# A change to a kernel

A Trainium2 kernel in Tile for eight cores. Each change is traced through the code before it is run; then its result is given, and at the end why.

## The inputs

From the reference program:

~~~python
kernel_name = 'mk_pixart_seq_d1_seqx_r2_deb1ea'
~~~

The reference program's inputs, by name, type and shape, before any split over the cores:

~~~text
x: bfloat16 [16, 512, 512]
ctx_1024: bfloat16 [16, 120, 512]
cond_1024: bfloat16 [16, 512]
L0_xcond_Wq: bfloat16 [512, 512]
L0_xcond_bq: bfloat16 [512]
L0_xcond_Wkv: bfloat16 [512, 1024]
L0_xcond_bkv: bfloat16 [1024]
L0_xcond_Wp: bfloat16 [512, 512]
L0_xcond_bp: bfloat16 [512]
L0_xcond_Wss_q: bfloat16 [512, 1024]
L0_xcond_bss_q: bfloat16 [1024]
L0_xcond_Wss_kv: bfloat16 [512, 1024]
L0_xcond_bss_kv: bfloat16 [1024]
~~~

## The kernel

This version passes the check below.

~~~python
import math
from concourse import act_sets, mybir
from concourse.masks import make_identity
from concourse.replica_groups import get_cc_xor_peer_info
BF = mybir.dt.bfloat16
F32 = mybir.dt.float32
ET = mybir.EngineType
AF = mybir.ActivationFunctionType
OP = mybir.AluOpType
P = 128
NB = 2
S = 120
GROUPS = [list(range(8))]
W8 = ("core_a", "core_b", "hbm")
TANH_SET = [s.name for s in act_sets.SETS].index("exp_and_others")
LNEXP_SET = [s.name for s in act_sets.SETS].index("natural_log_exp_and_others")
def input_shard_spec():
    return {
        "x": (W8, None, None),
        "ctx_1024": (W8, None, None),
        "L0_xcond_Wss_q": (None, W8),
        "L0_xcond_bss_q": (W8,),
        "L0_xcond_Wss_kv": (None, W8),
        "L0_xcond_bss_kv": (W8,),
    }
class Plan:
    def __init__(self, bufs):
        self.bufs = bufs
        self.tasks = {}
    def add(self, name, engs, fn, deps=(), at=0.0, slot=None, uses=(), due=None):
        assert name not in self.tasks, name
        self.tasks[name] = dict(engs=engs, fn=fn, deps=list(deps) + [n.split(".")[0] for n in uses], at=at, slot=slot, uses=list(uses), due=due)
    def run(self, free):
        done = set()
        for item in ORDER.split():
            name, eng = item.split(":")
            task = self.tasks[name]
            assert eng in task["engs"] and done.issuperset(task["deps"]), item
            task["fn"](eng)
            done.add(name)
        assert len(done) == len(self.tasks), set(self.tasks) - done
ORDER = """
ct:p th:a lnset:a sct:v ss:p bn01:v w0:p w1:p bnc0:a ssm:v bn00:v xch:g w3:p late:q w4:p bnc1:v rsc0:a w5:p
rs00:a xnc0:v bias:p w6:p rsc1:a biasv:v xn00:v ctp0:p rs01:a xnc1:v modt:p w8:p xn01:v xt00:p mod:v cm0:v w7:p
xm00:a ctp1:p xt10:p bn11:v w2:p kp0:p cm1:a xm10:v bn10:v w9:p qp00:p ke0:v rs1:a bn20:v qp10:p qe00:v xn11:v
s0:p xn10:v vp0:p qe10:v e0:a xb2:g bn21:v xt21:p xt20:p ve0:v xb0:g kp1:p xm21:v xm20:a bn30:v xb5:g s1:p
rs2:a pv0:p ke1:v e1:a xb1:g qp20:p xn21:v bn31:v qp21:p xb4:g xn20:v r0:a qe20:v xb3:g xt30:p qe21:v rs3:a
ot0:v xm30:a s2:p xb6:g xn30:v xt31:p xn31:v e2:a pv1:p xm31:v xb7:g y0:p qp31:p r1:a yt0:v s3:p qe31:v qp30:p
e3:a ot1:v xt41:p qe30:v pv2:p xm41:v xt40:p s4:p r2:a xm40:v vp1:p e4:a y1:p ot2:v ve1:v pv3:p yt1:v qp41:p
r3:a s5:p y2:p ot3:v e5:a qe41:v pv4:p yt2:v qp40:p r4:a y3:p qe40:v s6:p ot4:v yt3:v e6:a pv5:p y4:p r5:a s7:p
yt4:v e7:a ot5:v pv6:p y5:p r6:a yt5:v ot6:v pv7:p y6:p r7:a yt6:v ot7:v y7:p yt7:v
"""
def kernel(tc, ins, outs):
    nc = tc.nc
    out = outs[0]
    x, ctx, cond = ins["x"], ins["ctx_1024"], ins["cond_1024"]
    Wq, bq = ins["L0_xcond_Wq"], ins["L0_xcond_bq"]
    Wkv, bkv = ins["L0_xcond_Wkv"], ins["L0_xcond_bkv"]
    Wp, bp = ins["L0_xcond_Wp"], ins["L0_xcond_bp"]
    Wsq, bsq = ins["L0_xcond_Wss_q"], ins["L0_xcond_bss_q"]
    Wsk, bsk = ins["L0_xcond_Wss_kv"], ins["L0_xcond_bss_kv"]
    isq = 1.0 / math.sqrt(32.0)
    def act_set(i):
        nc.scalar.add_instruction(mybir.InstLoadActFuncSet(name=nc.get_next_instruction_name(), act_func_set_id=i, ins=[], outs=[]))
    with (
        tc.sbuf_pool(name="w", bufs=1) as wp,
        tc.sbuf_pool(name="wk", bufs=2) as wk,
        tc.psum_pool(name="ps", bufs=2) as ps,
        tc.psum_pool(name="pso", bufs=1) as pso,
        tc.psum_pool(name="pss", bufs=1) as pss,
        tc.manual_schedule(engines={ET.PE, ET.DVE, ET.Activation, ET.Pool, ET.SP}),
    ):
        act_set(TANH_SET)
        idn = wp.tile([P, P], BF, name="idn")
        make_identity(nc, idn[:])
        eps = wp.tile([P, 1], F32, name="eps")
        nc.vector.memset(eps[:], 1e-5)
        ones = wp.tile([S, 32], BF, name="ones")
        nc.vector.memset(ones[:], 1.0)
        c_sb = wp.tile([16, 512], BF, name="c_sb")
        nc.sync.dma_start(out=c_sb[:], in_=cond[:, :])
        wss = wp.tile([P, 2, 4, P], BF, name="wss")
        nc.sync.dma_start(out=wss[:, 0, :, :], in_=Wsq.rearrange("(p k) f -> p k f", k=4))
        nc.sync.dma_start(out=wss[:, 1, :, :], in_=Wsk.rearrange("(p k) f -> p k f", k=4))
        x_sb = [[wp.tile([P, 2, 512], BF, name=f"x_sb{b}{h}") for h in range(2)] for b in range(NB)]
        def load_x(b, h):
            nc.sync.dma_start(out=x_sb[b][h][:], in_=x[b].rearrange("(p j) c -> p j c", j=4)[:, 2 * h:2 * h + 2, :])
        load_x(0, 0)
        bss = wp.tile([16, 256], BF, name="bss")
        nc.gpsimd.dma_start(out=bss[:, 0:128], in_=bsq[:].partition_broadcast(16))
        nc.gpsimd.dma_start(out=bss[:, 128:256], in_=bsk[:].partition_broadcast(16))
        ctx_sb = wp.tile([S, NB, 512], BF, name="ctx_sb")
        nc.sync.dma_start(out=ctx_sb[:], in_=ctx.rearrange("b s c -> s b c"))
        wkv = wp.tile([P, 4, 1024], BF, name="wkv")
        nc.sync.dma_start(out=wkv[:, :, 0:512], in_=Wkv.rearrange("(k p) f -> p k f", p=P)[:, :, 0:512])
        bqk = wp.tile([8, P], BF, name="bqk")
        nc.sync.dma_start(out=bqk[0:4, :], in_=bq.rearrange("(m p) -> m p", p=P))
        nc.sync.dma_start(out=bqk[4:8, :], in_=bkv[0:512].rearrange("(m p) -> m p", p=P))
        wq = wp.tile([P, 4, 512], BF, name="wq")
        bv_bc = wp.tile([S, 512], BF, name="bv_bc")
        wpj = wp.tile([P, 4, 512], BF, name="wpj")
        bp_bc = wp.tile([P, 512], BF, name="bp_bc")
        def late_loads(e):
            nc.sync.dma_start(out=wq[:], in_=Wq.rearrange("(k p) f -> p k f", p=P))
            load_x(0, 1)
            nc.sync.dma_start(out=wkv[:, :, 512:1024], in_=Wkv.rearrange("(k p) f -> p k f", p=P)[:, :, 512:1024])
            nc.sync.dma_start(out=bv_bc[:], in_=bkv[512:1024].partition_broadcast(S))
            load_x(1, 0)
            load_x(1, 1)
            nc.sync.dma_start(out=wpj[:], in_=Wp.rearrange("(k p) f -> p k f", p=P))
            nc.sync.dma_start(out=bp_bc[:], in_=bp[:].partition_broadcast(P))
        AT = dict(c=10.8, wss=11.9, x00=12.7, bss=12.6, ctx=13.4, wk=15.0, bqk=15.2, wq=17.0, x01=17.9, wv=19.5, bv=19.9, x10=20.7, x11=21.5, wp=23.1, bp=23.5)
        th = wp.tile([P, 4, 16], F32, name="th")
        sct = wp.tile([P, 4, 16], BF, name="sct")
        ssm = wp.tile([16, 256], BF, name="ssm")
        ssr = wp.tile([16, NB, P], BF, name="ssr")
        mod = wp.tile([P, NB, 16], F32, name="mod")
        bqk_sb = wp.tile([P, 8], F32, name="bqk_sb")
        ev = [wp.tile([P, 8, 512], BF, name=f"ev{u}") for u in range(8)]
        cn = wp.tile([S, NB, 512], BF, name="cn")
        cT = wp.tile([P, 4, NB, S], BF, name="cT")
        kT = wp.tile([P, 4, NB, S], BF, name="kT")
        v_sb = [wp.tile([S, 512], BF, name=f"v_sb{b}") for b in range(NB)]
        hT = [wp.tile([P, 4, 512], BF, name=f"hT{b}") for b in range(NB)]
        qT = [wp.tile([P, 4, 512], BF, name=f"qT{b}") for b in range(NB)]
        guard = wp.tile([P, 8, 2], F32, name="guard")
        nmc = wp.tile([S, 1], F32, name="nmc")
        sqc = wp.tile([S, 1], F32, name="sqc")
        stc = wp.tile([S, 6], F32, name="stc")
        mvc = wp.tile([S, 2], F32, name="mvc")
        lvc = wp.tile([S, NB], F32, name="lvc")
        rsc = wp.tile([S, NB], F32, name="rsc")
        T = {}
        plan = Plan({"g": 2, "o": 1, "d": 1, "s": 1})
        add = plan.add
        def bank(tag, shape, dt, name):
            return (ps if tag == "g" else pso).tile(shape, dt, name=name, tag=tag)
        def f(e):
            T["ct"] = bank("g", [P, 4, 16], BF, "ct_ps")
            for k in range(4):
                nc.tensor.transpose(T["ct"][:, k, :], c_sb[:].rearrange("b (p k) -> b k p", k=4)[:, k, :], idn[0:16, 0:16])
        add("ct", {"p": 0.2}, f, at=AT["c"], slot="g")
        def f(e):
            nc.scalar.activation(out=th[:], in_=T["ct"][:], func=AF.Tanh, scale=0.5)
            act_set(LNEXP_SET)
        add("th", {"a": 0.2}, f, uses=["ct"])
        add("sct", {"v": 0.14}, lambda e: nc.vector.scalar_tensor_tensor(out=sct[:], in0=th[:], scalar=1.0, in1=T["ct"][:], op0=OP.add, op1=OP.mult), deps=["th"], uses=["ct"])
        add("lnset", {"a": 1.3}, lambda e: None, deps=["th"])
        def f(e):
            T["ss"] = bank("g", [16, 2, P], F32, "ss_ps")
            for k in range(4):
                nc.tensor.matmul(T["ss"][:], lhsT=sct[:, k, :], rhs=wss[:, :, k, :], start=(k == 0), stop=(k == 3))
        add("ss", {"p": 0.9}, f, deps=["sct"], at=AT["wss"], slot="g")
        def f(e):
            nc.vector.scalar_tensor_tensor(out=ssm[:], in0=T["ss"][:].rearrange("b t c -> b (t c)"), scalar=0.5, in1=bss[:], op0=OP.mult, op1=OP.add)
            nc.vector.tensor_copy(out=wq[0:16, 0, 0:2], in_=ssm[:, 0:2])
        add("ssm", {"v": 0.4}, f, uses=["ss"], at=AT["bss"])
        add("late", {"q": 1.0}, late_loads, deps=["ssm"])
        def f(e):
            with tc.collective(replica_groups=GROUPS, shared_outs=[ssr[:]], sems=1) as cc:
                n = cc.remote_dma_broadcast_einops(ssr[:], ssm[:], remote_sem=cc.sems[0], rearrange="R (S b) (t c) -> S (R t) b c", sizes={"t": 2, "b": 2})
                cc.wait_inc(cc.sems[0], n, acquire=[ssr[:]])
        add("xch", {"g": 2.1}, f, deps=["ssm"])
        def f(e):
            T["bias"] = bank("d", [P, 8], BF, "bias_ps")
            nc.tensor.transpose(T["bias"][:], bqk[:], idn[0:8, 0:8])
        add("bias", {"p": 0.15}, f, at=AT["bqk"], slot="d")
        add("biasv", {"v": 0.08}, lambda e: nc.vector.tensor_copy(out=bqk_sb[:], in_=T["bias"][:]), uses=["bias"])
        def f(e):
            T["mod"] = bank("d", [P, NB, 16], BF, "mod_ps")
            for b in range(NB):
                nc.tensor.transpose(T["mod"][:, b, :], ssr[:, b, :], idn[0:16, 0:16])
        add("modt", {"p": 0.2}, f, deps=["xch"], slot="d")
        def f(e):
            nc.vector.tensor_scalar(out=mod[:, :, 0:8], in0=T["mod"][:, :, 0:8], scalar1=1.0, scalar2=None, op0=OP.add)
            nc.vector.tensor_copy(out=mod[:, :, 8:16], in_=T["mod"][:, :, 8:16])
        add("mod", {"v": 0.2}, f, uses=["modt"])
        xn = [wp.tile([P, 2, 512], BF, name=f"xn{i}") for i in range(4)]
        srcs = {"c0": (ctx_sb[:, 0, :], S, cn[:, 0, :]), "c1": (ctx_sb[:, 1, :], S, cn[:, 1, :])}
        for i in range(4):
            for j in range(2):
                srcs[f"{i}{j}"] = (x_sb[i // 2][i % 2][:, j, :], P, xn[i][:, j, :])
        def moments(group, eng, members, at):
            mv = wp.tile([P, len(members), 2], F32, name=f"mv_{group}")
            lv = wp.tile([P, 2, len(members)], F32, name=f"lv_{group}")
            if any(srcs[m][1] < P for m in members):
                nc.vector.memset(mv[:], 1.0)
            for g, m in enumerate(members):
                src, n, dst = srcs[m]
                if eng == "v":
                    sm = wp.tile([P, 6], F32, name=f"sm_{m}")
                    def f(e, src=src, n=n, sm=sm, g=g):
                        nc.vector.bn_stats(out=sm[0:n, :], in_=src)
                        nc.vector.bn_aggr(out=mv[0:n, g, :], in_=sm[0:n, :])
                    add(f"bn{m}", {"v": 0.75}, f, at=at[g])
                else:
                    def f(e, src=src, n=n, g=g):
                        j1 = wk.tile([P, 512], BF, name="junk")
                        nc.scalar.activation(out=j1[0:n, :], in_=src, func=AF.Identity, scale=-1.0 / 512, accum_out=mv[0:n, g, 0:1])
                        j2 = wk.tile([P, 512], BF, name="junk")
                        nc.scalar.activation(out=j2[0:n, :], in_=src, func=AF.Square, bias=mv[0:n, g, 0:1], accum_out=mv[0:n, g, 1:2])
                    add(f"bn{m}", {"a": 1.35}, f, at=at[g], deps=["lnset"])
            def f(e):
                nc.scalar.activation(out=lv[:, 0, :], in_=mv[:, :, 1], func=AF.Ln, bias=eps[:], scale=1.0 if eng == "v" else 1.0 / 512)
                nc.scalar.activation(out=lv[:, 1, :], in_=lv[:, 0, :], func=AF.Exp, scale=-0.5)
            add(f"rs{group}", {"a": 0.45}, f, deps=[f"bn{m}" for m in members] + ["lnset"])
            for g, m in enumerate(members):
                src, n, dst = srcs[m]
                add(f"xn{m}", {"v": 0.33}, lambda e, src=src, n=n, dst=dst, g=g: nc.vector.tensor_scalar(out=dst, in0=src, scalar1=mv[0:n, g, 0:1], scalar2=lv[0:n, 1, g:g + 1], op0=OP.subtract if eng == "v" else OP.add, op1=OP.mult), deps=[f"rs{group}"])
        moments("c0", "a", ["c0"], [AT["ctx"]])
        moments("00", "v", ["00"], [AT["x00"]])
        moments("01", "v", ["01"], [AT["x00"]])
        moments("c1", "v", ["c1"], [AT["ctx"]])
        for i in range(1, 4):
            moments(str(i), "v", [f"{i}0", f"{i}1"], [AT[f"x{i // 2}{i % 2}"]] * 2)
        def modulate(e, out_, in_, b, k, t):
            s_, b_ = mod[:, b, 2 * k + t:2 * k + t + 1], mod[:, b, 8 + 2 * k + t:8 + 2 * k + t + 1]
            if e == "a":
                nc.scalar.activation(out=out_, in_=in_, func=AF.Identity, scale=s_, bias=b_)
            else:
                nc.vector.tensor_scalar(out=out_, in0=in_, scalar1=s_, scalar2=b_, op0=OP.mult, op1=OP.add)
        for b in range(NB):
            def f(e, b=b):
                T["ctp", b] = bank("g", [P, 4, P], BF, "ctp")
                for k in range(4):
                    nc.tensor.transpose(T["ctp", b][:, k, 0:S], cn[:, b, k * P:(k + 1) * P], idn[0:S, 0:S])
            add(f"ctp{b}", {"p": 0.35}, f, deps=[f"xnc{b}"], slot="g")
            def f(e, b=b):
                for k in range(4):
                    modulate(e, cT[:, k, b, :], T["ctp", b][:, k, 0:S], b, k, 1)
            add(f"cm{b}", {"a": 1.36, "v": 1.0}, f, deps=["mod"], uses=[f"ctp{b}"])
        CHUNKS = [(0,), (1,), (2, 3), (4, 5), (6, 7)]
        for i, us in enumerate(CHUNKS):
            b, n = us[0] // 4, len(us)
            q0 = us[0] % 4 * P
            for kk in range(n):
                tag = "od"[(i + kk) % 2] if i < 3 else "g"
                kn = 4 // n
                def f(e, i=i, us=us, kk=kk, tag=tag, n=n, kn=kn, b=b):
                    T["xt", i, kk] = bank(tag, [P, kn, n, P], BF, "xtp")
                    for j, u in enumerate(us):
                        for k in range(kn):
                            c = (kn * kk + k) * P
                            nc.tensor.transpose(T["xt", i, kk][:, k, j, :], xn[u // 2][:, u % 2, c:c + P], idn[:])
                add(f"xt{i}{kk}", {"p": 0.3}, f, deps=[f"xn{u // 2}{u % 2}" for u in us], slot=tag)
                def f(e, i=i, kk=kk, b=b, n=n, kn=kn, q0=q0):
                    for k in range(kn):
                        modulate(e, hT[b][:, kn * kk + k, q0:q0 + n * P], T["xt", i, kk][:, k, :, :].rearrange("p j q -> p (j q)"), b, kn * kk + k, 0)
                add(f"xm{i}{kk}", {"a": 0.91, "v": 0.64} if n == 2 else {"a": 1.4, "v": 0.85}, f, deps=["mod"], uses=[f"xt{i}{kk}"])
        def evac_bias(e, out_, in_, col):
            if e == "v":
                nc.vector.tensor_tensor(out=out_, in0=in_, in1=bqk_sb[:, col:col + in_.shape[1]].unsqueeze(2).to_broadcast([P, in_.shape[1], in_.shape[2]]), op=OP.add)
            else:
                for i in range(in_.shape[1]):
                    nc.scalar.activation(out=out_[:, i, :], in_=in_[:, i, :], func=AF.Identity, bias=bqk_sb[:, col + i:col + i + 1])
        for b in range(NB):
            def f(e, b=b):
                T["kp", b] = bank("g", [P, 4, S], F32, "kp")
                for m in range(4):
                    for k in range(4):
                        nc.tensor.matmul(T["kp", b][:, m, :], lhsT=wkv[:, k, m * P:(m + 1) * P], rhs=cT[:, k, b, :], start=(k == 0), stop=(k == 3))
            add(f"kp{b}", {"p": 1.05}, f, deps=[f"cm{b}"], at=AT["wk"], slot="g")
            add(f"ke{b}", {"v": 0.57, "a": 1.35}, lambda e, b=b: evac_bias(e, kT[:, :, b, :], T["kp", b][:], 4), deps=["biasv"], uses=[f"kp{b}"])
        for b in range(NB):
            def f(e, b=b):
                T["vp", b] = bank("g", [S, 512], F32, "vp")
                for k in range(4):
                    nc.tensor.matmul(T["vp", b][:], lhsT=cT[:, k, b, :], rhs=wkv[:, k, 512:1024], start=(k == 0), stop=(k == 3))
            add(f"vp{b}", {"p": 1.05}, f, deps=[f"cm{b}"], at=AT["wv"], slot="g")
            add(f"ve{b}", {"v": 0.6}, lambda e, b=b: nc.vector.tensor_tensor(out=v_sb[b][:], in0=T["vp", b][:], in1=bv_bc[:], op=OP.add), uses=[f"vp{b}"], at=AT["bv"])
        for i, us in enumerate(CHUNKS):
            b, n = us[0] // 4, len(us)
            q0 = us[0] % 4 * P
            for mm in range(n):
                mn = 4 // n
                def f(e, i=i, b=b, mm=mm, n=n, mn=mn, q0=q0):
                    T["qp", i, mm] = bank("g", [P, mn, n * P], F32, "qp")
                    for mi in range(mn):
                        m = mn * mm + mi
                        for k in range(4):
                            nc.tensor.matmul(T["qp", i, mm][:, mi, :], lhsT=wq[:, k, m * P:(m + 1) * P], rhs=hT[b][:, k, q0:q0 + n * P], start=(k == 0), stop=(k == 3))
                add(f"qp{i}{mm}", {"p": 1.08}, f, deps=[f"xm{i}{kk}" for kk in range(n)], at=AT["wq"], slot="g")
                add(f"qe{i}{mm}", {"v": 0.6, "a": 0.9 if n == 2 else 1.35}, lambda e, i=i, b=b, mm=mm, n=n, mn=mn, q0=q0: evac_bias(e, qT[b][:, mn * mm:mn * mm + mn, q0:q0 + n * P], T["qp", i, mm][:], mn * mm), deps=["biasv"], uses=[f"qp{i}{mm}"])
        def warm(name, at, slot_of=None):
            def f(e):
                if "warm" not in T:
                    T["warm"] = pss.tile([P, 4, 4, P], F32, name="sp")
                nc.tensor.matmul(T["warm"][:, 0, :, :].rearrange("p m q -> p (m q)"), lhsT=idn[:], rhs=wss[:, 0, :, :].rearrange("p k f -> p (k f)"), start=True, stop=True)
            add(name, {"p": 0.43}, f, at=at, deps=["ss"] if name == "w0" else ["w0"], slot="s" if name == "w0" else None, uses=[] if name == "w0" else ["w0"])
        WARM = 10
        for w in range(WARM):
            warm(f"w{w}", 12.9 + 0.43 * w)
        pr = [wp.tile([S, 4, 4, P], BF, name=f"pr{u}") for u in range(8)]
        for u in range(8):
            b = u // 4
            q0 = u % 4 * P
            i = [i for i, us in enumerate(CHUNKS) if u in us][0]
            def f(e, u=u, b=b, q0=q0):
                T["sp", u] = pss.tile([P, 4, 4, P], F32, name="sp")
                for m in range(4):
                    for j in range(4):
                        nc.tensor.matmul(T["sp", u][0:S, j, m, :], lhsT=kT[32 * j:32 * j + 32, m, b, :], rhs=qT[b][32 * j:32 * j + 32, m, q0:q0 + P], start=True, stop=True)
            add(f"s{u}", {"p": 0.45}, f, deps=[f"ke{b}"] + [f"qe{i}{mm}" for mm in range(len(CHUNKS[i]))], slot="s")
            add(f"e{u}", {"a": 1.76}, lambda e, u=u: nc.scalar.activation(out=pr[u][:], in_=T["sp", u][0:S], func=AF.Exp, scale=isq), uses=[f"s{u}"])
        xb, yt = {}, {}
        for u in range(8):
            b, j = u // 4, u % 4
            xb[u] = wp.tile([P, 512], F32, name=f"xb{u}")
            yt[u] = wp.tile([P, 512], BF, name=f"yt{u}")
            add(f"xb{u}", {"g": 1.15}, lambda e, u=u, b=b, j=j: nc.gpsimd.tensor_tensor(out=xb[u][:], in0=x_sb[b][j // 2][:, j % 2, :], in1=bp_bc[:], op=OP.add), at=AT["bp"], deps=["xch"])
            def f(e, u=u, b=b):
                T["d", u] = bank("d", [P, 4, P], F32, "dp")
                T["o", u] = bank("o", [P, 4, P], F32, "op")
                for m in range(4):
                    for j in range(4):
                        nc.tensor.matmul(T["d", u][32 * j:32 * j + 32, m, :], lhsT=ones[:], rhs=pr[u][:, j, m, :], start=True, stop=True)
                for m in range(4):
                    for j in range(4):
                        nc.tensor.matmul(T["o", u][32 * j:32 * j + 32, m, :], lhsT=v_sb[b][:, 128 * m + 32 * j:128 * m + 32 * j + 32], rhs=pr[u][:, j, m, :], start=True, stop=True)
            add(f"pv{u}", {"p": 0.65}, f, deps=[f"e{u}", f"ve{b}"], slot="d+o")
            def f(e, u=u):
                T["ld", u] = wk.tile([P, 4, P], F32, name="ld")
                nc.scalar.activation(out=T["ld", u][:], in_=T["d", u][:], func=AF.Ln, accum_out=guard[:, u, 0:1])
                T["rd", u] = wk.tile([P, 4, P], F32, name="rd")
                nc.scalar.activation(out=T["rd", u][:], in_=T["ld", u][:], func=AF.Exp, scale=-1.0, accum_out=guard[:, u, 1:2])
            add(f"r{u}", {"a": 1.22}, f, uses=[f"pv{u}.d"])
            def f(e, u=u):
                T["oT", u] = wk.tile([P, 4, P], BF, name="oT")
                nc.vector.tensor_tensor(out=T["oT", u][:], in0=T["o", u][:], in1=T["rd", u][:], op=OP.mult)
            add(f"ot{u}", {"v": 0.6}, f, deps=[f"r{u}"], uses=[f"pv{u}.o"])
            def f(e, u=u):
                T["y", u] = bank("g", [P, 512], F32, "yp")
                for k in range(4):
                    nc.tensor.matmul(T["y", u][:], lhsT=T["oT", u][:, k, :], rhs=wpj[:, k, :], start=(k == 0), stop=(k == 3))
            add(f"y{u}", {"p": 1.05}, f, deps=[f"ot{u}"], at=AT["wp"], slot="g")
            add(f"yt{u}", {"v": 0.6}, lambda e, u=u: nc.vector.tensor_tensor(out=yt[u][:], in0=T["y", u][:], in1=xb[u][:], op=OP.add), deps=[f"xb{u}"], uses=[f"y{u}"], due=3.0 * (7 - u))
        plan.run({"p": 8.6, "a": 10.3, "v": 8.9, "g": 11.0, "q": 12.0, "w": 0.0})
        with tc.collective(replica_groups=GROUPS, shared_outs=[e[:] for e in ev], sems=8) as cc:
            for arm in tc.SwitchCoreId([ET.Pool, ET.SP], n=128):
                rank = arm.logical % 8
                if rank != 0:
                    info = get_cc_xor_peer_info(arm.logical, rank)
                    for u in range(8):
                        cc.remote_dma(ev[u][:, rank, :], yt[u][:], remote_sem=cc.sems[u], pid=info.peer_pid, routing_id=info.peer_routing_id, dma_engine_mask=info.peer_dma_mask)
                else:
                    cc.wait_entry_barrier(synchronizes=[])
                    tot = sum(get_cc_xor_peer_info(arm.logical, r).peer_dma_mask.bit_count() for r in range(1, 8))
                    for u in range(8):
                        b, j = u // 4, u % 4
                        ov = out.rearrange("(r b) (p j) c -> b j p r c", b=2, j=4)[b, j]
                        nc.sync.dma_start(out=ov[:, 0, :], in_=yt[u][:])
                        cc.wait_inc(cc.sems[u], tot, acquire=[ev[u][:]])
                        nc.sync.dma_start(out=ov[:, 1:8, :], in_=ev[u][:, 1:8, :])
~~~

## The check

Each version is built for the chip and then run in the instruction-level simulator with its race detector on. The run must end, and the outputs must be finite and agree with the reference within bounds. A version can fail by a data race, a semaphore race, a deadlock, NaN or inf, wrong values, a read of memory that it has not written, or a refusal by the build. The simulator fills memory that was never written with NaN and refuses most reads of bytes that still belong to an earlier tile. Tile gives a tile its slot at its first write; tiles of one tag take their slots in the order in which the code first writes them, while other ready work may be reordered; a deadlock over slots is found when the kernel is built. The race detector takes semaphore waits and drains, with what follows from them, as order. Queue order serves between TensorE's matmuls and transposes, except in the row-tile case below; on another engine it does not order a compute instruction's write after an earlier compute instruction's read, whatever the distance. It also counts as data races, when nothing orders them, two engines on one PSUM bank and 32-partition quadrant, reads included; two matmuls from different row tiles of one tiling mode into one bank and quadrant; and two Pool instructions in which different Q7 cores both read or both write the same 16 partitions, the cores being counted from each operand's start partition. A wait on an engine's compute instruction covers its earlier compute instructions. Most reads of SBUF or PSUM bytes last written under another tensor's name are refused, padding included.

## Change 1, to the kernel above

~~~diff
--- before.py
+++ after.py
@@ -7,6 +7,9 @@
 ET = mybir.EngineType
 AF = mybir.ActivationFunctionType
 OP = mybir.AluOpType
+AX = mybir.AxisListType
+I32 = mybir.dt.int32
+LIMIT = 1e25
 P = 128
 NB = 2
 S = 120
@@ -77,6 +80,8 @@
         nc.vector.memset(eps[:], 1e-5)
         ones = wp.tile([S, 32], BF, name="ones")
         nc.vector.memset(ones[:], 1.0)
+        ones_f = wp.tile([P, 16], F32, name="ones_f")
+        nc.vector.memset(ones_f[:], 1.0)
         c_sb = wp.tile([16, 512], BF, name="c_sb")
         nc.sync.dma_start(out=c_sb[:], in_=cond[:, :])
         wss = wp.tile([P, 2, 4, P], BF, name="wss")
@@ -123,7 +128,8 @@
         v_sb = [wp.tile([S, 512], BF, name=f"v_sb{b}") for b in range(NB)]
         hT = [wp.tile([P, 4, 512], BF, name=f"hT{b}") for b in range(NB)]
         qT = [wp.tile([P, 4, 512], BF, name=f"qT{b}") for b in range(NB)]
-        guard = wp.tile([P, 8, 2], F32, name="guard")
+        guard = wp.tile([P, 2, 8], F32, name="guard")
+        nc.vector.memset(guard[:], 0.0)
         nmc = wp.tile([S, 1], F32, name="nmc")
         sqc = wp.tile([S, 1], F32, name="sqc")
         stc = wp.tile([S, 6], F32, name="stc")
@@ -301,7 +307,7 @@
                     for j in range(4):
                         nc.tensor.matmul(T["sp", u][0:S, j, m, :], lhsT=kT[32 * j:32 * j + 32, m, b, :], rhs=qT[b][32 * j:32 * j + 32, m, q0:q0 + P], start=True, stop=True)
             add(f"s{u}", {"p": 0.45}, f, deps=[f"ke{b}"] + [f"qe{i}{mm}" for mm in range(len(CHUNKS[i]))], slot="s")
-            add(f"e{u}", {"a": 1.76}, lambda e, u=u: nc.scalar.activation(out=pr[u][:], in_=T["sp", u][0:S], func=AF.Exp, scale=isq), uses=[f"s{u}"])
+            add(f"e{u}", {"a": 1.76}, lambda e, u=u: nc.scalar.activation(out=pr[u][:], in_=T["sp", u][0:S], func=AF.Exp, scale=isq, accum_out=guard[0:S, 1, u:u + 1]), uses=[f"s{u}"])
         xb, yt = {}, {}
         for u in range(8):
             b, j = u // 4, u % 4
@@ -320,9 +326,9 @@
             add(f"pv{u}", {"p": 0.65}, f, deps=[f"e{u}", f"ve{b}"], slot="d+o")
             def f(e, u=u):
                 T["ld", u] = wk.tile([P, 4, P], F32, name="ld")
-                nc.scalar.activation(out=T["ld", u][:], in_=T["d", u][:], func=AF.Ln, accum_out=guard[:, u, 0:1])
+                nc.scalar.activation(out=T["ld", u][:], in_=T["d", u][:], func=AF.Ln)
                 T["rd", u] = wk.tile([P, 4, P], F32, name="rd")
-                nc.scalar.activation(out=T["rd", u][:], in_=T["ld", u][:], func=AF.Exp, scale=-1.0, accum_out=guard[:, u, 1:2])
+                nc.scalar.activation(out=T["rd", u][:], in_=T["ld", u][:], func=AF.Exp, scale=-1.0, accum_out=guard[:, 0, u:u + 1])
             add(f"r{u}", {"a": 1.22}, f, uses=[f"pv{u}.d"])
             def f(e, u=u):
                 T["oT", u] = wk.tile([P, 4, P], BF, name="oT")
@@ -335,19 +341,75 @@
             add(f"y{u}", {"p": 1.05}, f, deps=[f"ot{u}"], at=AT["wp"], slot="g")
             add(f"yt{u}", {"v": 0.6}, lambda e, u=u: nc.vector.tensor_tensor(out=yt[u][:], in0=T["y", u][:], in1=xb[u][:], op=OP.add), deps=[f"xb{u}"], uses=[f"y{u}"], due=3.0 * (7 - u))
         plan.run({"p": 8.6, "a": 10.3, "v": 8.9, "g": 11.0, "q": 12.0, "w": 0.0})
-        with tc.collective(replica_groups=GROUPS, shared_outs=[e[:] for e in ev], sems=8) as cc:
+        fine = wp.tile([P, 16], F32, name="fine")
+        nc.vector.tensor_scalar(out=fine[:], in0=guard[:].rearrange("p a u -> p (a u)"), scalar1=LIMIT, scalar2=None, op0=OP.is_lt)
+        count = wp.tile([P, 1], F32, name="count")
+        nc.vector.tensor_reduce(out=count[:], in_=fine[:], axis=AX.X, op=OP.add)
+        total = pso.tile([16, 16], F32, name="total", tag="d")
+        nc.tensor.matmul(total[:], lhsT=ones_f[:, 0:16], rhs=count[:].to_broadcast([P, 16]), start=True, stop=True)
+        flag = wp.tile([16, 16], BF, name="flag")
+        nc.vector.tensor_scalar(out=flag[:], in0=total[:], scalar1=P * 16 - 0.5, scalar2=None, op0=OP.is_lt)
+        flags = wp.tile([16, 8, 16], BF, name="flags")
+        def gather(cc, sems, src, dst):
             for arm in tc.SwitchCoreId([ET.Pool, ET.SP], n=128):
                 rank = arm.logical % 8
                 if rank != 0:
                     info = get_cc_xor_peer_info(arm.logical, rank)
                     for u in range(8):
-                        cc.remote_dma(ev[u][:, rank, :], yt[u][:], remote_sem=cc.sems[u], pid=info.peer_pid, routing_id=info.peer_routing_id, dma_engine_mask=info.peer_dma_mask)
+                        cc.remote_dma(dst[u][:, rank, :], src[u][:], remote_sem=sems[u], pid=info.peer_pid, routing_id=info.peer_routing_id, dma_engine_mask=info.peer_dma_mask)
                 else:
                     cc.wait_entry_barrier(synchronizes=[])
                     tot = sum(get_cc_xor_peer_info(arm.logical, r).peer_dma_mask.bit_count() for r in range(1, 8))
                     for u in range(8):
                         b, j = u // 4, u % 4
                         ov = out.rearrange("(r b) (p j) c -> b j p r c", b=2, j=4)[b, j]
-                        nc.sync.dma_start(out=ov[:, 0, :], in_=yt[u][:])
-                        cc.wait_inc(cc.sems[u], tot, acquire=[ev[u][:]])
-                        nc.sync.dma_start(out=ov[:, 1:8, :], in_=ev[u][:, 1:8, :])
+                        nc.sync.dma_start(out=ov[:, 0, :], in_=src[u][:])
+                        cc.wait_inc(sems[u], tot, acquire=[dst[u][:]])
+                        nc.sync.dma_start(out=ov[:, 1:8, :], in_=dst[u][:, 1:8, :])
+        with tc.collective(replica_groups=GROUPS, shared_outs=[e[:] for e in ev] + [flags[:]], sems=9) as cc:
+            gather(cc, cc.sems, yt, ev)
+            n = cc.remote_dma_broadcast_einops(flags[:], flag[:], remote_sem=cc.sems[8], repeat="R p f -> S p R f")
+            cc.wait_inc(cc.sems[8], n, acquire=[flags[:]])
+        worst = wp.tile([1, 1], I32, name="worst")
+        nc.vector.tensor_reduce(out=worst[:], in_=flags[0:1, :, 0], axis=AX.X, op=OP.max)
+        redo = nc.values_load(worst[0:1, 0:1], min_val=0, max_val=1)
+        with tc.If(redo > 0):
+            y2 = {}
+            for u in range(8):
+                b, q0 = u // 4, u % 4 * P
+                sp = pss.tile([P, 4, 4, P], F32, name="sp")
+                for m in range(4):
+                    for j in range(4):
+                        nc.tensor.matmul(sp[:, j, m, 0:S], lhsT=qT[b][32 * j:32 * j + 32, m, q0:q0 + P], rhs=kT[32 * j:32 * j + 32, m, b, :], start=True, stop=True)
+                mx = wk.tile([P, 4, 4], F32, name="mx")
+                nc.vector.tensor_reduce(out=mx[:], in_=sp[:, :, :, 0:S], axis=AX.X, op=OP.max)
+                nm = wk.tile([P, 4, 4], F32, name="nm")
+                nc.vector.tensor_scalar(out=nm[:], in0=mx[:], scalar1=-isq, scalar2=None, op0=OP.mult)
+                pe = wk.tile([P, 4, 4, S], BF, name="pe")
+                den = wk.tile([P, 4, 4], F32, name="den")
+                for j in range(4):
+                    for m in range(4):
+                        nc.scalar.activation(out=pe[:, j, m, :], in_=sp[:, j, m, 0:S], func=AF.Exp, scale=isq, bias=nm[:, j, m:m + 1], accum_out=den[:, j, m:m + 1])
+                rc = wk.tile([P, 4, 4], F32, name="rc")
+                nc.vector.reciprocal(out=rc[:], in_=den[:])
+                pn = wk.tile([P, 4, 4, S], BF, name="pn")
+                nc.vector.tensor_tensor(out=pn[:], in0=pe[:], in1=rc[:].unsqueeze(3).to_broadcast([P, 4, 4, S]), op=OP.mult)
+                for h in range(2):
+                    tp = ps.tile([S, 2, 4, P], BF, name="tp", tag="g")
+                    for j in range(2):
+                        for m in range(4):
+                            nc.tensor.transpose(tp[:, j, m, :], pn[:, 2 * h + j, m, :], idn[:])
+                    nc.scalar.copy(out=pr[u][:, 2 * h:2 * h + 2, :, :], in_=tp[:])
+                op = pso.tile([P, 4, P], F32, name="op", tag="o")
+                for m in range(4):
+                    for j in range(4):
+                        nc.tensor.matmul(op[32 * j:32 * j + 32, m, :], lhsT=v_sb[b][:, 128 * m + 32 * j:128 * m + 32 * j + 32], rhs=pr[u][:, j, m, :], start=True, stop=True)
+                oT = wk.tile([P, 4, P], BF, name="oT")
+                nc.scalar.copy(out=oT[:], in_=op[:])
+                yp = ps.tile([P, 512], F32, name="yp", tag="g")
+                for k in range(4):
+                    nc.tensor.matmul(yp[:], lhsT=oT[:, k, :], rhs=wpj[:, k, :], start=(k == 0), stop=(k == 3))
+                y2[u] = wp.tile([P, 512], BF, name=f"y2{u}")
+                nc.vector.tensor_tensor(out=y2[u][:], in0=yp[:], in1=xb[u][:], op=OP.add)
+            with tc.collective(replica_groups=GROUPS, shared_outs=[e[:] for e in ev], sems=8) as cc2:
+                gather(cc2, cc2.sems, y2, ev)
~~~

### Trace

1. The diff, hunk by hunk.
 - Names `AX`, `I32`, `LIMIT = 1e25`.
 - New SBUF tile `ones_f` [128,16] F32, written by a VectorE memset.
 - `guard` becomes [128,2,8] and is memset to 0.0.
 - `e{u}` gains `accum_out=guard[0:S, 1, u:u + 1]`.
 - `r{u}` loses the Ln accumulator; its Exp now accumulates into `guard[:, 0, u:u + 1]`.
 - The tail adds `fine`, `count`, `total` (PSUM tag "d"), `flag`, `flags`; `gather` wraps the old output code; the collective has 9 semaphores, the ninth for a flag broadcast.
 - Then come `worst`, `values_load` and a `tc.If`, whose body adds `wk` tags `mx`, `nm`, `pe`, `den`, `rc`, `pn`, the PSUM tiles `sp`, `tp`, `op`, `yp`, eight `y2` tiles in `wp`, and a second collective `cc2`.

2. `guard`: who writes it before `fine` reads it? The memset covers 128×16 floats. For u=0, `e0` writes rows 0..119 of column 8 and `r0` writes all rows of column 0; u=4 uses columns 12 and 4; u=7 uses 15 and 7. Rows 120..127 of columns 8..15 keep the memset's 0.0, so nothing unwritten is read. The memset and the accumulator outputs are on different engines, but both name the same tile, and Tile inserts that wait.

3. The count. `fine` is 1.0 where `guard` < 1e25. With ordinary scores each row gives 16, so `count` is 16. The matmul sums 128 rows: 2048. The threshold is `P * 16 - 0.5` = 2047.5, and 2048 < 2047.5 is false, so `flag` is 0. An overflowed column would give at most 2047 and a flag of 1. The constants agree.

4. `total` is [16,16] F32, 64 bytes in one bank of tag "d", after the last `dp` tile. `lhsT` is [128,16] and `rhs` is `count` broadcast with a zero step, 16 columns; both are F32 in SBUF. The output goes to PSUM as F32. The `flag` read takes one PSUM input. No engine rule on the page is broken.

5. `flags` [16,8,16] BF is filled by the broadcast from eight cores; `cc.wait_inc(cc.sems[8], n, acquire=[flags[:]])` precedes `flags[0:1, :, 0]`. `sems[8]` is apart from `sems[0..7]`, which `gather` uses, so no wait there can be met by the other stream's increments. Lowering of the `repeat` pattern is not printed.

6. PSUM in the branch. `sp` is 4×4×128×4 = 8192 bytes, four banks; row tile j writes `sp[:, j, m, 0:S]`, that is bank j only, so different row tiles never share a bank. `tp` is 2×4×128×2 = 2048 bytes, one bank of tag "g". `op` takes tag "o" and `yp` tag "g". The pools still hold 2 + 2 + 4 = 8 banks. The transposes go from [128,120] to [120,128], which matches `pr[u]`. Reads of `sp[:, :, :, 0:S]` touch written columns only.

7. Does the branch fit in SBUF? Its tiles take slots at build time even if `redo` is 0 at run time. `wp` has `bufs=1`, and each distinct name is its own tag, so `y2{u}` shares no slot with `yt{u}`. Bytes per partition of the large passing tiles:
 - idn 256, ones 64, c_sb 1024, wss 2048, x_sb 4×2048 = 8192, bss 512, ctx_sb 2048, wkv 8192, bqk 256, wq 4096, bv_bc 1024, wpj 4096, bp_bc 1024: 32832.
 - th 256, sct 128, ssm 512, ssr 512, mod 128, bqk_sb 32: 1568, running 34400.
 - ev 8×8192 = 65536: 99936.
 - cn 2048, cT 1920, kT 1920, v_sb 2×1024 = 2048: 107872.
 - hT 8192 and qT 8192: 124256. guard 64 and xn 4×2048 = 8192: 132512.
 - pr 8×4×4×128×2 = 32768: 165280. xb 8×2048 = 16384: 181664. yt 8×1024 = 8192: 189856.
 - `wk`, two slots each: junk 2048, ld 4096, rd 4096, oT 2048: 12288, giving 202144.
 The statistics tiles are small and add about 1 KiB.

8. The additions: ones_f 64, fine 64, count and worst a few bytes each, flag 32, flags 256: about 450. `y2`: 8×1024 = 8192. `pe` is 4×4×120×2 = 3840, two slots, 7680; `pn` the same, 7680. `mx`, `nm`, `den`, `rc` are 64 bytes, two slots each: 512. `oT` reuses its tag. The sum is about 24510.

9. 202144 + 24510 = 226654, before the small tiles. The Trainium skill's SBUF page gives 224 KiB active per partition on trn2, less 16 KiB of DMA-descriptor scratch: about 208 KiB. The version before fits, with about 10 KB left. This one exceeds the limit by more than 13 KB.

10. Could something close that gap? All four pools are open for the whole body in one `with`, and the `If` opens no pool of its own, so no pool's space is returned before the branch. The only SBUF tag that the branch shares with the plan is `oT`, already counted. Were the scratch not reserved, 229376 bytes would hold about 227.7 KB barely; but the kernel issues `nc.gpsimd.dma_start`, whose descriptor rings live in that scratch. The gap stays open on the printed lines.

11. The remaining places. `cc2` rewrites `ev` after the first gather's reads, with `wait_entry_barrier(synchronizes=[])`; this runs only if `redo` is 1, which step 3 makes unlikely. How `tc.If` behaves inside `manual_schedule` is not printed.

12. Weighing: the run-time path up to the flag holds together in shape, value and order. The space overrun depends on no schedule and is met at build time, before any instruction runs. The forecast is a refusal for lack of SBUF space, chiefly from `pe`, `pn` and `y2`; the doubt left is whether the allocator really withholds the 16 KiB.

Verdict before the run: the build refuses it (chance of passing: 17 in 100).

### Result

The version was refused by the build.

~~~text
ValueError: Not enough space for pool "wk" with 27.5 kb per partition, max_allocated=0 in MemoryType.SB. There was 13.03125 kb per partition left
Pool allocated at kernel.py:87
~~~

## Trying a fix

Step 9 found this overflow. Pool "wk" asks 27.5 kb and 13.03125 kb is left. The branch tiles `pe` and `pn` take 15 kb in two slots each, while the equally large `ld` and `rd` slots lie dead there; sharing them leaves 12.5 kb.

~~~diff
--- before.py
+++ after.py
@@ -386,5 +386,5 @@
                 nm = wk.tile([P, 4, 4], F32, name="nm")
                 nc.vector.tensor_scalar(out=nm[:], in0=mx[:], scalar1=-isq, scalar2=None, op0=OP.mult)
-                pe = wk.tile([P, 4, 4, S], BF, name="pe")
+                pe = wk.tile([P, 4, 4, S], BF, name="pe", tag="ld")
                 den = wk.tile([P, 4, 4], F32, name="den")
                 for j in range(4):
@@ -393,5 +393,5 @@
                 rc = wk.tile([P, 4, 4], F32, name="rc")
                 nc.vector.reciprocal(out=rc[:], in_=den[:])
-                pn = wk.tile([P, 4, 4, S], BF, name="pn")
+                pn = wk.tile([P, 4, 4, S], BF, name="pn", tag="rd")
                 nc.vector.tensor_tensor(out=pn[:], in0=pe[:], in1=rc[:].unsqueeze(3).to_broadcast([P, 4, 4, S]), op=OP.mult)
                 for h in range(2):
~~~

Each new tile needs 3840 bytes and each shared slot has 4096, so the pool shrinks by 15360 bytes to 12.5 kb, with about half a kilobyte to spare. Every `ld` and `rd` tile has its last reader in the plan, ahead of the branch. The risk is a second fault hidden by the refusal: the conditional collective, the register load or the flag broadcast under the manual schedule. Passing is somewhat likelier than not. Chance of passing: 64 in 100.

The patched version was refused by the build.

~~~text
ValueError: Not enough space for pool "wk" with 19.5 kb per partition, max_allocated=0 in MemoryType.SB. There was 13.03125 kb per partition left
Pool allocated at kernel.py:70
~~~

### A second try, on top of the first

The run shows that the first patch fell short. Its cause had the slots wrong: an `ld` or `rd` tile is 4*128*4 = 2048 bytes, and 4096 is the two slots together. Sharing made each tag grow to 3840 bytes a slot, so two slots of `junk` 1024, `ld` 3840, `rd` 3840, `oT` 1024 and four statistics tiles of 64 come to 19.5 kb. The message leaves 13.03125 kb, which is 6.47 short. Change 1 also takes eight `y2` tiles of 1024 bytes from `wp`, the 8 kb missing from that remainder. This repair returns them. The four `xn` tiles hold exactly eight [128, 512] BF halves, and their last readers, the `xt` transposes, precede the branch. Unlike `yt`, they feed no remote send of the first gather.

~~~diff
--- before.py
+++ after.py
@@ -410,5 +410,5 @@
                 for k in range(4):
                     nc.tensor.matmul(yp[:], lhsT=oT[:, k, :], rhs=wpj[:, k, :], start=(k == 0), stop=(k == 3))
-                y2[u] = wp.tile([P, 512], BF, name=f"y2{u}")
+                y2[u] = xn[u // 2][:, u % 2, :]
                 nc.vector.tensor_tensor(out=y2[u][:], in0=yp[:], in1=xb[u][:], op=OP.add)
             with tc.collective(replica_groups=GROUPS, shared_outs=[e[:] for e in ev], sems=8) as cc2:
~~~

Without the `y2` tiles `wp` leaves 21.03125 kb, and `wk` asks 19.5 kb, so the pools fit with about 1.5 kb to spare. Each half of an `xn` tile is written once in the branch and then sent, as `y2` was. What remains is that the build has not yet reached the branch: the conditional collective, the register load and the flag broadcast are untried. The space fault is very likely gone; a hidden one is the main doubt. Chance of passing: 66 in 100.

The patched version passed the check.

The run confirms that the pools now fit. The patch cures the fault, though it was not run on a chip. No result shows whether the branch ran. `y2` loses storage of its own, and `pe` and `pn` must wait for free `ld` and `rd` slots.

In the first try, "equally large", "each shared slot has 4096" and both totals of 12.5 kb are false: a slot had 2048 bytes. So are "shrinks by 15360 bytes" and the half kilobyte to spare: the pool shrank by 8192 bytes. In the second, "the build has not yet reached the branch" is false: 19.5 kb counts its tiles.

Writing `pn` over `pe`, with default tags and `y2` in `xn`, would make 20 kb.

## Why change 1 failed

A pool takes the largest tile of each tag, times its `bufs`, and the build reserves this for branch tiles too, whatever `redo` is. The message shows it, and the Trainium skill's SBUF page gives the limit of about 208 KiB after descriptor scratch. Before the change no branch tiles existed: `wk` needed 12288 bytes, which would fit even beside the grown `w`.

On a chip. The build refuses this version, so no program exists and nothing reaches a chip.

The trace in hindsight. The forecast was right, and steps 7 to 9 decided it. The total of 226654 lacks only about 1 KiB of small tiles. Step 10 is false in "All four pools are open": five are, `w`, `wk`, `ps`, `pso` and `pss`; only two of them take SBUF, so its conclusion stands. The doubt in step 12, whether the 16 KiB is withheld, is settled: the space left agrees with 208 KiB. Steps 5 and 11 left the `repeat` lowering and `tc.If` under the manual schedule open; the refusals do not test them, but the patched version keeps both and passes. No second fault showed: the second refusal is the same shortage, smaller.

To carry over. When a change adds a fallback branch to a kernel that nearly fills SBUF, add its tiles to the totals in bytes, multiplying the largest tile of each tag by that tag's `bufs` and counting each distinct tile name as a tag of its own where none is given, even if the branch seldom runs. Before a new tile shares a tag, compare the size of one slot, not of all of them.
